# A change to a kernel

A Trainium2 kernel in raw Bass. Each change is traced through the code before it is run; then its result is given, and at the end why.

## The inputs

The reference program's inputs, by name, type and shape:

~~~text
x: float32 [2, 512, 128]
ctx_1024: float32 [2, 154, 128]
mask_BxS2_bk0: bool [2, 154]
mask_BxS_ik0: int32 [2, 512]
L0_xattn_Wq: float32 [32, 128]
L0_xattn_bq: float32 [32]
L0_xattn_Wk: float32 [32, 128]
L0_xattn_bk: float32 [32]
L0_xattn_Wo: float32 [128, 1024]
L0_xattn_bo: float32 [128]
L0_ffn_ln1_w: float32 [128]
L0_ffn_ln1_b: float32 [128]
L0_ffn_ln2_w: float32 [128]
L0_ffn_ln2_b: float32 [128]
L0_ffn_conv_w: float32 [128, 1, 3]
L0_ffn_attn_w: float32 [128, 384]
L0_ffn_proj_w: float32 [128, 128]
L0_ffn_router_w: float32 [128, 4]
L0_ffn_expert_wv: float32 [4, 128, 1024]
L0_ffn_expert_proj: float32 [4, 512, 128]
L1_xattn_Wq: float32 [128, 1024]
L1_xattn_Wkv: float32 [128, 2048]
L1_xattn_Wout: float32 [1024, 128]
L1_xattn_bout: float32 [128]
L1_ffn_Win: float32 [128, 64]
L1_ffn_bin_: float32 [64]
L1_ffn_W1: float32 [64, 16]
L1_ffn_b1: float32 [64, 16]
L1_ffn_W2: float32 [64, 16]
L1_ffn_b2: float32 [64]
L1_ffn_Wout: float32 [64, 128]
L1_ffn_bout: float32 [128]
~~~

## The kernel

This version passes the check below. Parts that the changes do not touch are left out, as marked.

~~~python
from contextlib import ExitStack
import numpy as np
import concourse.bass as bass
from concourse import mybir
F32 = mybir.dt.float32
BF16 = mybir.dt.bfloat16
I32 = mybir.dt.int32
U8 = mybir.dt.uint8
ALU = mybir.AluOpType
ACT = mybir.ActivationFunctionType
AX = mybir.AxisListType
P = 128
B, T, D = 2, 512, 128
QT = T // P
NT = B * QT
KEYS = 154
KM, KR = 128, 26
KPAD = 160
HA, HDA = 8, 4
HB, HDB = 16, 8
HC, HDC = 16, 64
GH = 8
BANK_HEADS = ((0, 3), (3, 6), (6, 8))
UW = GH * KEYS
BLK = GH + GH // 4
E, FF = 4, 512
FC = FF // P
SLOTS = QT + E - 1
NS = B * SLOTS
NEG = -1.0e30
EPS = 1.0e-5
MASK_NEG = 1.0e6
M1 = 64
ROWS = 96
SPLIT = 9 * HDB
SHIFT = SPLIT + 3
HG = 4
(V_LN1W, V_LN1B, V_LN2W, V_LN2B, V_CONV, V_W1, V_B1, V_W2, V_BIN, V_B2, V_BQ, V_BK, V_HM) = (
    0, 1, 2, 3, 4, 7, 15, 23, 31, 32, 33, 34, 35)
V_N = 43
R_BO, R_BOUT1, R_BOUT2, R_RANK, R_N = 0, 1, 2, 3, 4
class Own:
    def __init__(self, eng, sem):
        self.eng, self.sem, self.n = eng, sem, 0
    def __call__(self, ins):
        ins.then_inc(self.sem, 1)
        self.n += 1
    def wait(self):
        self.eng.wait_ge(self.sem, self.n)
class Carve:
    def __init__(self, tensor):
        self.t, self.at = tensor, 0
    def f32(self, cols, rows=P):
        a = self.t[0:rows, self.at:self.at + cols]
        self.at += cols
        return a
    def bf16(self, cols, rows=P):
        return self.f32(cols // 2, rows).bitcast(BF16)
def program(nc, t_in, out):
    ctx = ExitStack()
    with ctx:
        def sb(name, shape, dt=F32):
            return ctx.enter_context(nc.sbuf_tensor(name, shape, dt))
        def sem(name):
            return ctx.enter_context(nc.semaphore(name))
        X = sb("X", [P, NT, D])
        U = sb("U", [P, NT, D])
        XN = sb("XN", [P, NT, D])
        XT = sb("XT", [P, B, T])
        HT = sb("HT", [P, B, T + 2])
# ... lines 71 to 115 left out
        WW = sb("WW", [P, GH, D])
# ... lines 117 to 137 left out
        BIGW = 22000
# ... lines 139 to 141 left out
        PN = [c.f32(BLK * P) for _ in range(2)]
        PT = [c.f32(BLK * P).rearrange("p (n q) -> p n q", n=BLK) for _ in range(2)]
# ... lines 144 to 148 left out
        KTA = c.f32(B * KEYS, HA * HDA).rearrange("p (b k) -> p b k", b=B)
# ... lines 150 to 179 left out
        G = c.f32(2 * FF).rearrange("p (r f) -> p r f", r=2)
        GT = c.f32(2 * FC * P).rearrange("p (r f t) -> p r f t", r=2, f=FC)
        YS = c.f32(B * SLOTS * D).rearrange("p (b s d) -> p b s d", b=B, s=SLOTS)
        assert c.at <= 2 * HB * T
        c.at = 2 * HB * T + 8 * T
        XS = c.f32(SLOTS * D).rearrange("p (s d) -> p s d", s=SLOTS)
        assert c.at <= BIGW, c.at
        XST = [HC2[:].rearrange("p b t -> p (b t)"), HT[:].rearrange("p b t -> p (b t)")]
# ... lines 188 to 190 left out
        RJ = c.f32(GH * B * T).rearrange("p (j t) -> p j t", j=GH)
        inner = c.f32(2 * B * T).rearrange("p (r t) -> p r t", r=2)
        assert c.at <= BIGW, c.at
        PS = ctx.enter_context(nc.psum_tensor("PS", [P, 8, 512], F32))
        scr_qk = nc.dram_tensor("scr_qk", (B, 2, SPLIT, HB, T), BF16, kind="Internal").ap()
        scr_x = [nc.dram_tensor(f"scr_x{b}", (SLOTS * P, D), F32, kind="Internal").ap() for b in range(B)]
        scr_y = [nc.dram_tensor(f"scr_y{b}", (SLOTS * P, D), F32, kind="Internal").ap() for b in range(B)]
        scr_m = nc.dram_tensor("scr_m", (B, 3, HB * QT * P), BF16, kind="Internal").ap()
        F_UNIT = (3, 6, 9)
        F_QKV = (14,30)
        F_LN = 26
        F_LATE = 32
        def prec_jobs():
            for c in range(HC // 2 + 1):
                if c < HC // 2:
                    yield "k", c, 2
                    yield "v", c, 1
                if c >= 1:
                    yield "kk", 2 * c - 2, 1
                    yield "kk", 2 * c - 1, 1
                if c >= 2 and c % 2 == 0:
                    for b in range(B):
                        yield "vw", (c // 2 - 1, b), 1
                        yield "vr", (c // 2 - 1, b), 1
        PREC = list(prec_jobs())
        def fold_bank(n):
            return n % 3 if n < F_LATE else 6 + n % 2
        for b in range(B):
            PREC.insert(F_QKV[b], ("xv", b, 1))
        N_PREC = sum(j[2] for j in PREC)
# ... lines 221 to 226 left out
        LNS = ("a", "u", "b", "m", "c", "d")
# ... lines 228 to 256 left out
        m_ready = [sem(f"m_ready{b}") for b in range(B)]
        st_mm, st_exp, av_step, yg_ready = sem("st_mm"), sem("st_exp"), sem("av_step"), sem("yg_ready")
        y_turned, y_norm, yT_mm, yT_ready, proj_mm, attn_added = (sem(n) for n in (
            "y_turned", "y_norm", "yT_mm", "yT_ready", "proj_mm", "attn_added"))
        logit_mm, routed = sem("logit_mm"), sem("routed")
        chosen_ready, rank_mm, placed = sem("chosen_ready"), sem("rank_mm"), sem("placed")
        slots_zeroed = sem("slots_zeroed")
        scattered = [sem(f"scattered{b}") for b in range(B)]
        slots_loaded = [sem(f"slots_loaded{b}") for b in range(B)]
        slots_stored = [sem(f"slots_stored{b}") for b in range(B)]
        gathered = [sem(f"gathered{b}") for b in range(B)]
        slot_turned, slot_T = sem("slot_turned"), sem("slot_T")
        hid_mm, gate_ready, g_ready, g_turned, gT_ready, moe_mm, y_ready, moe_added = (sem(n) for n in (
            "hid_mm", "gate_ready", "g_ready", "g_turned", "gT_ready", "moe_mm", "y_ready", "moe_added"))
        cb_mm, cb_ready, b2_ready, inner_ready, ww_ready = (sem(n) for n in (
            "cb_mm", "cb_ready", "b2_ready", "inner_ready", "ww_ready"))
        s_in_mm, s_in_ready, relu_ready, ffn_mm, ffn_added = (sem(n) for n in (
            "s_in_mm", "s_in_ready", "relu_ready", "ffn_mm", "ffn_added"))
        stored = sem("stored")
        own_dve = sem("own_dve")
        UNITS = {"A": NT, "C": 2 * NT}
        PER = {"A": 1, "C": 2}
        LN_BANK = 7
        R_AT, R_COLS = 64, (QT + 1) * E
        Z_EARLY, Z_WOUT, Z_SLOT, Z_ALL = 8, 9, 11, 18 + SLOTS
        PARTS = ((0, QT), (QT, NT - 1), (NT - 1, NT))
        S_BANK = (7, 1, 0)
        PIECES = (((0, 2), 2), ((2, 4), 3), ((7, 8), 6), ((4, 6), 4), ((6, 7), 5))
        PART_PIECES = ((0, 1), (3, 4), (2,))
        LAST = 2
        J_JOIN = GH - 2
        J_FIRST = 2
        J_EARLY1 = 4
        J_EARLY = 6
        J_SUM = 6
        Y_BANK = (4, 5, 6, 4)
        M_TURN = 32 + 2
        M_MERGE = 32+10
        S_MAX = (64 - M_MERGE) // 2
        S_TAIL = 17
        S_LN = 21
        S_RANK = 24
        SLOT_PARTS = ((0, QT), (QT, SLOTS))
        N_YT, N_PROJ, N_LNM, N_LOGIT, N_RANK, N_LNC = 0, 1, 3, 3, 4, SLOTS + 4
        U_LNC, U_LND = 7, 2 * QT + 6
        PREA = ([("kk", 0, k) for k in range(3)] + [("vw", 0, k) for k in range(2)] + [("kk", 1, k) for k in range(3)]
                + [("vr", 0, 0)] + [("vw", 1, k) for k in range(2)] + [("vr", 1, 0)])
        def max_parts(m):
            if m < M_MERGE:
                return [((0, 1), 2 * (m % 3), s_mm, s_max, m + 1)]
            k = 2 * (m - M_MERGE)
            return [((j,), 5 + (k + j) % 3, s1_mm, s1_max, k + j + 1) for j in range(2)]
        def av_bank(b, g):
            return 4 + g % 2 if b else 4
        ident = cst[:, 0, :]
        identb, mask_qk, mask_kq = cstb[:, 0, :], cstb[:, 1, :], cstb[:, 2, :]
        block = ctx.enter_context(nc.Block())
        @block.sync
        def _(sp):
# ... lines 316 to 342 left out
            for b in range(B):
                sp.dma_start(scr_x[b].rearrange("(s p) d -> p s d", p=P),
                             zrow[:].unsqueeze(1).to_broadcast([P, SLOTS, D])).then_inc(slots_zeroed, 16)
            for j in range(2):
                sp.dma_start(win2[:, 64 * j:64 * j + 64], i["D_Win"]).then_inc(ld_d, 16)
# ... lines 348 to 374 left out
            for b in range(B):
                sp.wait_ge(scattered[b], 16 * QT)
                if b:
                    sp.wait_ge(slot_turned, len(SLOT_PARTS) * b)
                sp.dma_start(XS, scr_x[b].rearrange("(s p) d -> p s d", p=P)).then_inc(slots_loaded[b], 16)
            for b in range(B):
                sp.wait_ge(y_ready, SLOTS * (b + 1))
                sp.dma_start(scr_y[b].rearrange("(s p) d -> p s d", p=P), YS[:, b]).then_inc(slots_stored[b], 16)
            for k, ((lo, hi), _) in enumerate(PIECES):
                sp.wait_ge(ffn_added, k + 1)
                sp.dma_start(out.rearrange("b (t p) d -> p (b t) d", p=P)[:, lo:hi, :], X[:, lo:hi, :]).then_inc(stored, 16)
            sp.wait_ge(stored, 16 * len(PIECES))
        @block.gpsimd
        def _(pool):
# ... lines 389 to 397 left out
            def ln_rsqrt(name, seqs=range(B), tiles=None):
                for b in seqs:
                    pool.wait_ge(ln_var[name], b + 1)
                    s = slice(*(tiles or (b * QT, b * QT + QT)))
                    pool.tensor_tensor(rstd[:, s], ve[:, s], minus_half[:, s], ALU.pow).then_inc(ln_rstd[name], 1)
# ... lines 403 to 419 left out
            pool.iota(fullk[:], [[0, E], [P, QT]], base=0, channel_multiplier=0, allow_small_or_imprecise_dtypes=True).then_inc(zeroed, 1)
            pool.iota(slotk[:], [[1, SLOTS], [0, E - 1]], base=0, channel_multiplier=0, allow_small_or_imprecise_dtypes=True).then_inc(zeroed, 1)
            for s in range(SLOTS):
                pool.memset(slotw[:, s, :], float(E ** s)).then_inc(zeroed, 1)
            for r, base in enumerate((0, -1)):
# ... lines 425 to 428 left out
            pool.memset(kz, 0.0).then_inc(zeroed, 1)
            unit_norms("A", {NT - 1: lambda: ln_rsqrt("u", (0,))})
            ln_rsqrt("b", (0,))
            ln_rsqrt("u", (1,))
# ... lines 433 to 452 left out
            def scatter(b):
                pool.wait_ge(placed, b + 1)
                pool.wait_ge(slots_zeroed, 16 * B)
                for t in range(QT):
                    pool.indirect_dma_start(scr_x[b], bass.IndirectOffsetOnAxis(ap=pos[:, b, t:t + 1], axis=0),
                                            XN[:, QT * b + t, :], None).then_inc(scattered[b], 16)
            def gather(b):
                pool.wait_ge(slots_stored[b], 16)
                for t in range(QT):
                    pool.indirect_dma_start(XN[:, QT * b + t, :], None, scr_y[b],
                                            bass.IndirectOffsetOnAxis(ap=pos[:, b, t:t + 1], axis=0)).then_inc(gathered[b], 16)
            ln_rsqrt("m", (0,))
            scatter(0)
            ln_rsqrt("m", (1,))
            scatter(1)
            gather(0)
            ln_rsqrt("c", (0,))
            pool.wait_ge(ln_rstd["c"], 1)
            pool.wait_ge(hid_mm, NS)
            pool.memset(PN[0][:, GH * P:BLK * P], 0.0).then_inc(zeroedC, 1)
            def second_blocks():
                pool.wait_ge(unit_norm["C"], 2)
                pool.wait_ge(moe_mm, NS)
                pool.memset(PN[1][:, GH * P:BLK * P], 0.0).then_inc(zeroedC, 1)
                pool.wait_ge(zeroedC, 2)
            pool.wait_ge(zeroedC, 1)
            unit_norms("C", {1: second_blocks, 3: lambda: gather(1), 5: lambda: ln_rsqrt("c", (1,)), 2 * QT + 3: lambda: ln_rsqrt("d", (0,))})
            for part in range(1, len(PARTS)):
                ln_rsqrt("d", (part,), PARTS[part])
        @block.vector
        def _(dve):
            own = Own(dve, own_dve)
            tile = lambda n: slice(n, n + 1)
            def ln_stats(name, src, b, ready, tiles=None):
                ready()
                lo, hi = tiles or (b * QT, b * QT + QT)
                for n in range(lo, hi):
                    own(dve.bn_stats(stats[:, n, :], src[:, n, :]))
                own.wait()
                for n in range(lo, hi):
                    own(dve.bn_aggr(mv[:, n, :], stats[:, n, :]))
                own.wait()
                s = slice(lo, hi)
                dve.tensor_scalar(ve[:, s], mv[:, s, 1], EPS, None, ALU.add).then_inc(ln_var[name], 1)
            def ln_apply(name, src, dst, b, tiles=None):
                dve.wait_ge(ln_rstd[name], b + 1)
                for n in range(*(tiles or (b * QT, b * QT + QT))):
                    dve.tensor_scalar(dst[:, n, :], src[:, n, :], mv[:, n, 0:1], rstd[:, tile(n)],
                                      ALU.subtract, ALU.mult).then_inc(ln_norm[name], 1)
# ... lines 502 to 531 left out
            def add_tile(st, n):
                dve.wait_ge(tile_mm[st], n + 1)
                dve.tensor_tensor(X[:, n, :], PS[:, 6, 0:D], X[:, n, :], ALU.add).then_inc(tile_added[st], 1)
            for b in range(B):
                ln_stats("a", X, b, lambda: dve.wait_ge(ld_x[b], 16))
            dve.wait_ge(ld_vec, 16)
            dve.tensor_scalar(bqA, vec[0:32, V_HM:V_HM + HA], vec[0:32, V_BQ:V_BQ + 1], None, ALU.mult).then_inc(bqA_ready, 1)
# ... lines 539 to 543 left out
            def keys_by_head(b):
                dve.tensor_tensor(KzA[0:HA * HDA, b], KTA[:, b:b + 1, :].to_broadcast([32, HA, KEYS]),
                                  vec[0:32, V_HM:V_HM + HA].unsqueeze(2).to_broadcast([32, HA, KEYS]),
                                  ALU.mult).then_inc(kzA_ready, 1)
# ... lines 548 to 562 left out
            def x_plus(b, row):
                s = slice(QT * b, QT * b + QT)
                own(dve.tensor_tensor(X[:, s, :], X[:, s, :], row.unsqueeze(1).to_broadcast([P, QT, D]), ALU.add))
                own.wait()
            def constants():
                dve.wait_ge(ld_rows, 32)
                for b in range(B):
                    x_plus(b, rowv[:, R_BO, :])
                dve.tensor_scalar(beforeb[:], cst[:, 1, :], 0.0, None, ALU.is_lt).then_inc(consts_ready, 1)
                dve.tensor_copy(cstb[:], cst[:]).then_inc(consts_ready, 1)
                own(dve.tensor_copy(rowbias[:], maskx[:]))
                own.wait()
                own(dve.tensor_scalar(rowbias[:], rowbias[:], -1.0, 1.0, ALU.mult, ALU.add))
                own.wait()
                own(dve.tensor_scalar(rowbias[:], rowbias[:], -MASK_NEG, None, ALU.mult))
# ... lines 578 to 581 left out
            def ln_u_stats(b):
                ln_stats("u", X, b, lambda: dve.wait_ge(tile_added["A"], QT * b + QT))
            def ln_b_stats(b):
                ln_apply("u", X, U, b)
                ln_stats("b", U, b, lambda: dve.wait_ge(ln_norm["u"], QT * b + QT))
            def convolve(b):
                dve.wait_ge(ln_T["b"], b + 1)
                dve.wait_ge(zeroed, Z_ALL)
                h = HT[:, b, :]
                o = HC2[:, b, :]
                own(dve.tensor_scalar(o, h[:, 0:T], vec[:, V_CONV:V_CONV + 1], None, ALU.mult))
                own.wait()
                own(dve.scalar_tensor_tensor(o, h[:, 1:T + 1], vec[:, V_CONV + 1:V_CONV + 2], o, ALU.mult, ALU.add))
                own.wait()
                dve.scalar_tensor_tensor(o, h[:, 2:T + 2], vec[:, V_CONV + 2:V_CONV + 3], o,
                                         ALU.mult, ALU.add).then_inc(conv_ready, 1)
            def rotate(b):
                dve.wait_ge(ld_b, 64)
                for s in range(2):
                    dve.wait_ge(qkv_mm, 4 * b + 2 * s + 2)
                    own(dve.tensor_tensor(qk[:, s], PS[:, 3 + 2 * s, :], cossin[:, 0], ALU.mult))
                    own(dve.tensor_tensor(tsin[:, s], PS[:, 4 + 2 * s, :], cossin[:, 1], ALU.mult))
                own.wait()
                dve.tensor_tensor(qk, qk, tsin, ALU.add).then_inc(qk_ready, 1)
            def split_first():
                dve.wait_ge(qk_ready, 1)
                dve.tensor_copy(P3[:, :, 0, :], qk).then_inc(part_ready[0], 1)
                dve.wait_ge(part_ready[0], 1)
                own(dve.tensor_tensor(qk, qk, P3[:, :, 0, :], ALU.subtract))
                own.wait()
                dve.tensor_copy(P3[:, :, 1, :], qk).then_inc(part_ready[0], 1)
                dve.wait_ge(part_ready[0], 2)
                dve.tensor_tensor(P3[:, :, 2, :], qk, P3[:, :, 1, :], ALU.subtract).then_inc(part_ready[0], 1)
# ... lines 615 to 627 left out
            def split_maxima(b):
                dve.wait_ge(m_turned, b + 1)
                mt = PS[0:HB * QT, 6, 0:P]
                own(dve.tensor_scalar(nmf[:, 0], mt, -1.0, None, ALU.mult))
                own.wait()
                own(dve.tensor_copy(nm3[:, b, 0], nmf[:, 0]))
                own.wait()
                own(dve.tensor_tensor(nmf[:, 1], nmf[:, 0], nm3[:, b, 0], ALU.subtract))
                own.wait()
                own(dve.tensor_copy(nm3[:, b, 1], nmf[:, 1]))
                own.wait()
                dve.tensor_tensor(nm3[:, b, 2], nmf[:, 1], nm3[:, b, 1], ALU.subtract).then_inc(m_split, 1)
            def maximum(m):
                b, n = divmod(m, 32)
                hp, qt = divmod(n, QT)
                for heads, bank, mm_done, max_done, count in max_parts(m):
                    k = len(heads)
                    h = 2 * hp + heads[0]
                    dve.wait_ge(mm_done, count)
                    dve.tensor_reduce(mB[:, b, h:h + k, qt], PS[:, bank:bank + k, 0:(qt + 1) * P],
                                      AX.X, ALU.max).then_inc(max_done, 1)
            def copy_outputs(b, groups):
                for g in groups:
                    dve.wait_ge(av_step, QT * (4 * b + g + 1))
                    if b:
                        dve.wait_ge(y_turned, QT * b)
                    dve.tensor_copy(yg[:, g, :], PS[:, av_bank(b, g), :]).then_inc(yg_ready, 1)
            def normalise_outputs(b):
                for qt in range(QT):
                    n = QT * b + qt
                    dve.wait_ge(y_turned, n + 1)
                    yv = PS[:, Y_BANK[qt], :].rearrange("p (h m) -> p h m", h=HB)
                    own(dve.reciprocal(rB[:, n % 2, :].unsqueeze(2), yv[:, :, HDB:HDB + 1]))
                    own.wait()
                    if b:
                        dve.wait_ge(yT_mm, b)
                    dve.tensor_tensor(yn[:, qt].rearrange("p (h d) -> p h d", h=HB), yv[:, :, 0:HDB],
                                      rB[:, n % 2, :].unsqueeze(2).to_broadcast([P, HB, HDB]), ALU.mult).then_inc(y_norm, 1)
            def add_attention(b):
                dve.wait_ge(proj_mm, b + 1)
                s = slice(QT * b, QT * b + QT)
                dve.tensor_tensor(U[:, s, :], PS[:, 5, :].rearrange("p (t d) -> p t d", t=QT), U[:, s, :],
                                  ALU.add).then_inc(attn_added, 1)
            def x_plus_u(b):
                s = slice(QT * b, QT * b + QT)
                own(dve.tensor_tensor(X[:, s, :], X[:, s, :], U[:, s, :], ALU.add))
                own.wait()
            def route(b):
                s = slice(QT * b, QT * b + QT)
                dve.wait_ge(logit_mm, b + 1)
                L = PS[:, 6, b * QT * E:(b + 1) * QT * E].rearrange("p (n e) -> p n e", e=E)
                dve.tensor_copy(lg[:, 0, s], L).then_inc(routed, 1)
                dve.wait_ge(routed, b + 1)
                own(dve.tensor_reduce(mx[:, 0, s], lg[:, 0, s], AX.X, ALU.max))
                own.wait()
                own(dve.tensor_tensor(lg[:, 1, s], lg[:, 0, s], mx[:, 0, s].unsqueeze(2).to_broadcast([P, QT, E]), ALU.is_equal))
                own.wait()
                own(dve.tensor_tensor(lg[:, 2, s], lg[:, 1, s],
                                      rowv[:, R_RANK, 0:QT * E].rearrange("p (n e) -> p n e", e=E), ALU.mult))
                own.wait()
                own(dve.tensor_reduce(mx[:, 1, s], lg[:, 2, s], AX.X, ALU.max))
                own.wait()
                dve.wait_ge(zeroed, Z_ALL)
                dve.tensor_tensor(chosen[:, b, 0:QT], lg[:, 2, s], mx[:, 1, s].unsqueeze(2).to_broadcast([P, QT, E]),
                                  ALU.is_equal).then_inc(chosen_ready, 1)
            def place_rows(b):
                dve.wait_ge(rank_mm, b + 1)
                R = PS[:, 6, R_AT + b * R_COLS:R_AT + (b + 1) * R_COLS].rearrange("p (t e) -> p t e", e=E)
                own(dve.tensor_tensor(over[:], R[:, QT, :].unsqueeze(2).to_broadcast([P, E, QT]), fullk[:], ALU.is_gt))
                own.wait()
                own(dve.scalar_tensor_tensor(sums[:], lower[:], 0.0, over[:].rearrange("p e k -> p (e k)").unsqueeze(1).to_broadcast([P, 2 * E, E * QT]),
                                             ALU.is_lt, ALU.mult))
                own.wait()
                own(dve.tensor_reduce(place[:], sums[:], AX.X, ALU.add))
                own.wait()
                own(dve.scalar_tensor_tensor(rank[:, 0], place[:, 0:E].unsqueeze(1).to_broadcast([P, QT, E]), float(P), R[:, 0:QT, :],
                                             ALU.mult, ALU.add))
                own(dve.tensor_tensor(past[:], place[:, E:2 * E - 1].unsqueeze(1).to_broadcast([P, SLOTS, E - 1]),
                                      slotk[:], ALU.is_le))
                own.wait()
                own(dve.tensor_tensor(rank[:, 1], rank[:, 0], chosen[:, b, 0:QT], ALU.mult))
                own(dve.tensor_tensor(past[:], past[:], slotw[:], ALU.mult))
                own.wait()
                own(dve.tensor_reduce(posf[:], rank[:, 1], AX.X, ALU.add))
                own(dve.tensor_reduce(slot_ef[:], past[:].rearrange("p s e -> p (s e)"), AX.X, ALU.add))
                own.wait()
                own(dve.tensor_copy(slot_e[:, b], slot_ef[:]))
                dve.tensor_copy(pos[:, b], posf[:]).then_inc(placed, 1)
            def fold_last():
                dve.wait_ge(ld_d, 64)
                for j in range(GH):
                    dve.tensor_scalar(WW[:, j, :], wout2[:], vec[:, V_W2 + j:V_W2 + j + 1], None, ALU.mult).then_inc(ww_ready, 1)
                dve.tensor_scalar(b2r[:], ones[0:M1, :], vec[0:M1, V_B2:V_B2 + 1], None, ALU.mult).then_inc(b2_ready, 1)
                dve.wait_ge(cb_mm, 1)
                dve.tensor_tensor(cbias[:], PS[:, LN_BANK, 0:D], rowv[:, R_BOUT2, :], ALU.add).then_inc(cb_ready, 1)
            def ln_m(b):
                ln_stats("m", U, b, lambda: dve.wait_ge(attn_added, b + 1))
                x_plus_u(b)
                dve.wait_ge(v_ready, B)
                ln_apply("m", U, XN, b)
            def gates(n):
                dve.wait_ge(gate_ready, n + 1)
                if n >= 2:
                    dve.wait_ge(g_turned, n - 1)
                dve.tensor_tensor(G[:, n % 2], sg[:, n % 2], PS[:, 2 * (n % 2) + 1, :], ALU.mult).then_inc(g_ready, 1)
            def keep_slot(n):
                b, i = divmod(n, SLOTS)
                dve.wait_ge(moe_mm, n + 1)
                dve.tensor_copy(YS[:, b, i], PS[:, 5, 0:D]).then_inc(y_ready, 1)
            def add_experts(b):
                dve.wait_ge(gathered[b], 16 * QT)
                s = slice(QT * b, QT * b + QT)
                dve.tensor_tensor(X[:, s, :], X[:, s, :], XN[:, s, :], ALU.add).then_inc(moe_added, 1)
            for m in range(M_TURN):
                maximum(m)
# ... lines 743 to 750 left out
                    copy_outputs(0, (step // QT - 1,))
            split_maxima(1)
            copy_outputs(0, range(S_MAX // QT, 4))
            normalise_outputs(0)
            add_attention(0)
            ln_m(0)
            copy_outputs(1, (0,))
            fold_last()
            route(0)
            place_rows(0)
            copy_outputs(1, (1, 2, 3))
            normalise_outputs(1)
            for n in range(NS):
                gates(n)
                if n >= 2:
                    keep_slot(n - 2)
                if n == N_PROJ:
                    add_attention(1)
                    ln_stats("m", U, 1, lambda: dve.wait_ge(attn_added, 2))
                    x_plus_u(1)
                    ln_apply("m", U, XN, 1)
                elif n == N_LOGIT:
                    route(1)
                elif n == N_RANK:
                    place_rows(1)
                elif n == N_LNC:
                    add_experts(0)
                    ln_stats("c", X, 0, lambda: dve.wait_ge(moe_added, 1))
                    ln_apply("c", X, XN, 0)
                    dve.wait_ge(ln_norm["c"], QT)
                    x_plus(0, rowv[:, R_BOUT1, :])
            def ln_c_stats():
                add_experts(1)
                ln_stats("c", X, 1, lambda: dve.wait_ge(moe_added, B))
            def ln_c_second():
                ln_apply("c", X, XN, 1)
                dve.wait_ge(ln_norm["c"], NT)
                x_plus(1, rowv[:, R_BOUT1, :])
            def ln_d_first():
                ln_apply("d", X, XN, 0)
                dve.wait_ge(ln_norm["d"], QT)
                dve.wait_ge(cb_ready, 1)
                x_plus(0, cbias[:])
            units("C", lambda u: rowbias[:, tile(u // 2)], {
                0: lambda: keep_slot(NS - 2),
                1: lambda: keep_slot(NS - 1),
                4: ln_c_stats,
                5: ln_c_second,
                2 * QT + 3: lambda: ln_stats("d", X, 0, lambda: dve.wait_ge(tile_added["C"], QT)),
                2 * QT + 5: ln_d_first})
            def sum_inner(b, js):
                def part(i):
                    i.then_inc(inner_ready, 1)
# ... lines 804 to 817 left out
            def add_last(b):
                for k in PART_PIECES[b]:
                    (lo, hi), bank = PIECES[k]
                    dve.wait_ge(ffn_mm, k + 1)
                    dve.tensor_tensor(X[:, lo:hi, :], PS[:, bank, 0:(hi - lo) * D].rearrange("p (t d) -> p t d", d=D),
                                      X[:, lo:hi, :], ALU.add).then_inc(ffn_added, 1)
            add_tile("C", NT - 2)
            ln_stats("d", X, 1, lambda: dve.wait_ge(tile_added["C"], NT - 1), PARTS[1])
            sum_inner(0, range(1))
            ln_apply("d", X, XN, 1, PARTS[1])
            sum_inner(0, range(1, J_SUM))
            add_tile("C", NT - 1)
            ln_stats("d", X, 2, lambda: dve.wait_ge(tile_added["C"], NT), PARTS[2])
            ln_apply("d", X, XN, 2, PARTS[2])
            sum_inner(0, range(J_SUM, GH))
# ... lines 833 to 840 left out
        def _(act):
            def copy(dst, src, scale=1.0):
                return act.activation(dst, src, ACT.Copy, scale=scale)
            def ln_out(name, dst, w=None, bias=None, seqs=range(B)):
                for b in seqs:
                    act.wait_ge(ln_turned[name], b + 1)
                    if w is None:
                        copy(dst[:, b, :], PS[:, LN_BANK, :]).then_inc(ln_T[name], 1)
                    else:
                        act.activation(dst[:, b, :], PS[:, LN_BANK, :], ACT.Identity,
                                       scale=w, bias=bias).then_inc(ln_T[name], 1)
# ... lines 852 to 868 left out
            def copy_A(m0, m1):
                for m in range(m0, m1):
                    kind, b, k = PREA[m]
                    bank = 3 + m % 3
                    act.wait_ge(preA_mm, 1 + m + 1)
                    if kind == "kk":
                        h0, h1 = BANK_HEADS[k]
                        copy(kkA[:, b, h0 * KEYS:h1 * KEYS], PS[:, bank, 0:(h1 - h0) * KEYS], 0.5).then_inc(preA_act, 1)
                    elif kind == "vw":
                        copy(vwAm[:, b, 512 * k:512 * k + 512], PS[:, bank, :]).then_inc(preA_act, 1)
                    else:
                        copy(vwAr[:, b].rearrange("p g o -> p (g o)"), PS[:, bank, 0:2 * D]).then_inc(preA_act, 1)
# ... lines 881 to 911 left out
            ln_out("a", XT, seqs=(1,))
            units("A", {0: lambda: copy_A(7, 10), 1: lambda: copy_A(10, len(PREA)), NT: lambda: copy_C(0, F_UNIT[0]),
                        NT + 1: lambda: copy_C(F_UNIT[0], F_UNIT[1])})
            ln1 = (vec[:, V_LN1W:V_LN1W + 1], vec[:, V_LN1B:V_LN1B + 1])
            ln_out("b", HT[:, :, 2:T + 2], *ln1, seqs=(0,))
            copy_C(F_UNIT[1], F_LN)
            ln_out("b", HT[:, :, 2:T + 2], *ln1, seqs=(1,))
            copy_C(F_LN, len(PREC))
            act.wait_ge(scr_written[B - 1], 16 * 6)
            def turn_outputs(b):
                act.wait_ge(yT_mm, b + 1)
                copy(yT[:].rearrange("p t q -> p (t q)"), PS[:, LN_BANK, :]).then_inc(yT_ready, 1)
            ln2 = (vec[:, V_LN2W:V_LN2W + 1], vec[:, V_LN2B:V_LN2B + 1])
            def slots_out(b, part):
                lo, hi = SLOT_PARTS[part]
                act.wait_ge(slot_turned, len(SLOT_PARTS) * b + part + 1)
                act.activation(XST[b][:, lo * P:hi * P], PS[:, LN_BANK, 0:(hi - lo) * P], ACT.Identity,
                               scale=ln2[0], bias=ln2[1]).then_inc(slot_T, 1)
            def copy_gates(n):
                act.wait_ge(g_turned, n + 1)
                if n >= 2:
                    act.wait_ge(moe_mm, n - 1)
                copy(GT[:, n % 2].rearrange("p f t -> p (f t)"), PS[:, 4, :]).then_inc(gT_ready, 1)
            for n in range(B * 4 * QT * 2):
                s, pair = divmod(n, 2)
                w = T - P * (s % QT)
                act.wait_ge(st_mm, n + 1)
                if s >= 2:
                    act.wait_ge(av_step, s - 1)
                slot = 4 * (s % 2) + 2 * pair
                act.activation(PTb[:, slot:slot + 2, 0:w], PS[:, 2 * pair:2 * pair + 2, 0:w], ACT.Exp,
                               scale=float(HDB) ** -0.5).then_inc(st_exp, 1)
                if n == 2 * S_TAIL + 1:
                    turn_outputs(0)
                if n == 2 * S_LN + 1:
                    ln_out("m", XT, *ln2, seqs=(0,))
            for part in range(len(SLOT_PARTS)):
                slots_out(0, part)
            for n in range(NS):
                act.wait_ge(hid_mm, n + 1)
                if n >= 2:
                    act.wait_ge(g_ready, n - 1)
                act.activation(sg[:, n % 2], PS[:, 2 * (n % 2), :], ACT.Silu).then_inc(gate_ready, 1)
                if n == N_YT:
                    turn_outputs(1)
                elif n == N_LNM:
                    ln_out("m", XT, *ln2, seqs=(1,))
                if n >= 1:
                    copy_gates(n - 1)
                if n == SLOTS - 1:
                    for part in range(len(SLOT_PARTS)):
                        slots_out(1, part)
                elif n == N_LNC + 1:
                    ln_out("c", XT, seqs=(0,))
            copy_gates(NS - 1)
            def ln_d_out(b):
                lo, hi = PARTS[b]
                act.wait_ge(ln_turned["d"], b + 1)
                copy(XT[:].rearrange("p b t -> p (b t)")[:, lo * P:hi * P], PS[:, LN_BANK, 0:(hi - lo) * P]).then_inc(ln_T["d"], 1)
            def inner_input(b):
                lo, hi = PARTS[b]
                act.wait_ge(s_in_mm, b + 1)
                act.activation(sT[:, lo * P:hi * P], PS[:, S_BANK[b], 0:(hi - lo) * P], ACT.Identity,
                               bias=vec[:, V_BIN:V_BIN + 1]).then_inc(s_in_ready, 1)
                act.wait_ge(s_in_ready, b + 1)
            def inner_units(b, js):
                c = slice(PARTS[b][0] * P, PARTS[b][1] * P)
                for j in js:
                    act.activation(RJ[:, j, c], sT[:, c], ACT.Relu, scale=vec[:, V_W1 + j:V_W1 + j + 1],
                                   bias=vec[:, V_B1 + j:V_B1 + j + 1]).then_inc(relu_ready, 1)
            def first_inner():
                inner_input(0)
                inner_units(0, range(J_FIRST))
            units("C", {U_LNC: lambda: ln_out("c", XT, seqs=(1,)), U_LND: lambda: ln_d_out(0),
                        2 * NT - 1: first_inner, 2 * NT: lambda: inner_units(0, range(J_FIRST, J_EARLY))})
            ln_d_out(1)
            inner_input(1)
# ... lines 989 to 995 left out
        def _(pe):
            def mm(o, lhsT, rhs, start=True, stop=True):
                return pe.matmul(o, lhsT, rhs, start=start, stop=stop)
            def turn(name, src, seqs=range(B)):
                for b in seqs:
                    pe.wait_ge(ln_norm[name], QT * b + QT)
                    if b:
                        pe.wait_ge(ln_T[name], b)
                    for t in range(QT):
                        i = pe.transpose(PS[:, LN_BANK, t * P:t * P + P], src[:, QT * b + t, :], ident)
                    i.then_inc(ln_turned[name], 1)
            def units(st, kk, vwm, vwr, between={}):
                n_u, per = UNITS[st], PER[st]
                for u in range(n_u + 3):
                    if u < n_u:
                        n, hg = divmod(u, per)
                        b, t = divmod(n, QT)
                        if t == 0 and hg == 0:
# ... lines 1014 to 1041 left out
                    if 2 <= u <= n_u + 1:
# ... lines 1043 to 1046 left out
                        elif st == "A":
                            pe.wait_ge(preA_act, len(PREA))
                        else:
                            pe.wait_ge(gT_ready, NS)
                            pe.wait_ge(y_ready, NS)
                        for k in range(BLK):
                            i = pe.transpose(PS[:, 3 + k // 4, (k % 4) * P:(k % 4) * P + P],
# ... lines 1054 to 1130 left out
            def first_gap():
                fold_A(3, 7)
                turn("a", XN, (1,))
                fold_A(7, 10)
            def second_gap():
                fold_C(F_UNIT[0], F_UNIT[1])
                turn("b", XN, (0,))
# ... lines 1138 to 1140 left out
            def queries_keys(b):
                pe.wait_ge(conv_ready, b + 1)
                if b:
                    pe.wait_ge(qk_ready, b)
                else:
                    pe.wait_ge(tile_added["A"], NT)
                for s in range(4):
                    mm(PS[:, 3 + s, :], aqkv[:, s, :], HC2[:, b, :]).then_inc(qkv_mm, 1)
# ... lines 1149 to 1158 left out
            def turn_maxima(b):
                pe.wait_ge(*((s1_max, 2 * (64 - M_MERGE)) if b else (s_max, 32)))
                if b:
                    pe.wait_ge(m_split, b)
                pe.transpose(PS[0:HB * QT, 6, 0:P], mB[:, b].rearrange("p h t -> p (h t)"), ident).then_inc(m_turned, 1)
# ... lines 1164 to 1183 left out
            for m in range(32):
                scores_for_maximum(m)
                if m >= 2 and m % 2 == 0 and late < len(PREC):
                    fold_C(late, late + 1)
                    late += 1
            fold_C(late, len(PREC))
            for m in range(32, M_MERGE):
                scores_for_maximum(m)
# ... lines 1192 to 1194 left out
            def outputs(s):
                bg, kt = divmod(s, QT)
                b, g = divmod(bg, 4)
                pe.wait_ge(st_exp, 2 * s + 2)
                if s == 0:
                    pe.wait_ge(v_ready, B)
                if kt == 0:
# ... lines 1202 to 1205 left out
                    elif bg == 5:
                        pe.wait_ge(attn_added, 1)
                    elif bg >= 6:
                        pe.wait_ge(yg_ready, bg - 1)
# ... lines 1210 to 1212 left out
                i.then_inc(av_step, 1)
            def turn_outputs(b, tiles):
                for qt in tiles:
                    if qt == 0:
                        pe.wait_ge(yg_ready, 4 * b + 4)
                        pe.wait_ge(m_split, B)
                        if b:
                            pe.wait_ge(routed, b)
                    if qt == QT - 1:
                        pe.wait_ge(y_norm, QT * b + 1)
                    for g in range(4):
                        i = pe.transpose(PS[:, Y_BANK[qt], g * P:g * P + P], yg[:, g, qt * P:qt * P + P], ident)
                    i.then_inc(y_turned, 1)
            def turn_normalised(b):
                pe.wait_ge(y_norm, QT * b + QT)
                if b:
                    pe.wait_ge(cb_ready, 1)
                for qt in range(QT):
                    i = pe.transpose(PS[:, LN_BANK, qt * P:qt * P + P], yn[:, qt], ident)
                i.then_inc(yT_mm, 1)
            def project_outputs(b):
                pe.wait_ge(yT_ready, b + 1)
                for qt in range(QT):
                    i = mm(PS[:, 5, qt * P:qt * P + P], yT[:, qt], projw[:])
                i.then_inc(proj_mm, 1)
            def logits(b):
                pe.wait_ge(ln_T["m"], b + 1)
                for t in range(QT):
                    n = QT * b + t
                    i = mm(PS[:, 6, n * E:n * E + E], XT[:, b, t * P:t * P + P], rw[:])
                i.then_inc(logit_mm, 1)
            def rank_rows(b):
                pe.wait_ge(chosen_ready, b + 1)
                R = PS[:, 6, R_AT + b * R_COLS:R_AT + (b + 1) * R_COLS].rearrange("p (t e) -> p t e", e=E)
                mm(R, beforeb[:], chosen[:, b], stop=False)
                for t in range(QT):
                    i = mm(R[:, t + 1:, :], onesb[:], chosen[:, b, t:t + 1, :].to_broadcast([P, QT - t, E]),
                           start=False, stop=t == QT - 1)
                i.then_inc(rank_mm, 1)
            def turn_slots(b, part):
                lo, hi = SLOT_PARTS[part]
                if part == 0:
                    pe.wait_ge(slots_loaded[b], 16)
                    pe.wait_ge(cb_ready, 1)
                    pe.wait_ge(ln_T["m"], b + 1)
                else:
                    pe.wait_ge(slot_T, len(SLOT_PARTS) * b + part)
                for t in range(lo, hi):
                    i = pe.transpose(PS[:, LN_BANK, (t - lo) * P:(t - lo) * P + P], XS[:, t, :], ident)
                i.then_inc(slot_turned, 1)
            slot_of = []
            def load_slots(b):
                pe.wait_ge(placed, b + 1)
                packed = pe.value_load(slot_e[0:1, b, 0:1], min_val=0, max_val=E ** SLOTS - 1)
                for t in range(SLOTS):
                    slot_of.append(pe.snap((packed >> (2 * t)) & (E - 1)))
            for s in range(2 * 16):
                b, step = divmod(s, 16)
                if s == 16:
                    outputs(s - 1)
                if step == 0:
                    pe.wait_ge(ones_ready, 16 * B)
                    pe.wait_ge(m_ready[b], 16)
                g, kt = divmod(step, QT)
                w = T - kt * P
                for pair in range(2):
# ... lines 1279 to 1294 left out
                if s == 16:
                    turn_outputs(0, range(QT))
                    turn_normalised(0)
                elif s == S_TAIL + 1:
# ... lines 1299 to 1303 left out
                    pe.wait_ge(b2_ready, 1)
                    mm(PS[:, LN_BANK, 0:D], b2r[:], wout2[0:M1, :]).then_inc(cb_mm, 1)
                elif s == S_RANK:
                    rank_rows(0)
            outputs(31)
            turn_slots(0, 0)
            turn_outputs(1, range(QT - 1))
            turn_slots(0, 1)
            load_slots(0)
            turn_outputs(1, (QT - 1,))
            wv_flat = wv.rearrange("p e n -> p (e n)")
            pj_flat = pj.rearrange("p e f d -> p (e f d)")
            def hidden(n):
                b, i = divmod(n, SLOTS)
                if n == 0:
                    pe.wait_ge(ld_moe, 32)
                if i == 0:
                    pe.wait_ge(slot_T, len(SLOT_PARTS) * (b + 1))
                if n >= 2:
                    pe.wait_ge(g_ready, n - 1)
                x = XST[b][:, i * P:i * P + P]
                mm(PS[:, 2 * (n % 2), :], x, wv_flat[:, bass.ds(slot_of[n] * (2 * FF), FF)])
                mm(PS[:, 2 * (n % 2) + 1, :], x, wv_flat[:, bass.ds(slot_of[n] * (2 * FF) + FF, FF)]).then_inc(hid_mm, 1)
            def turn_gates(n):
                pe.wait_ge(g_ready, n + 1)
                if n >= 1:
                    pe.wait_ge(gT_ready, n)
                for f in range(FC):
                    i = pe.transpose(PS[:, 4, f * P:f * P + P], G[:, n % 2, f * P:f * P + P], ident)
                i.then_inc(g_turned, 1)
            def project(n):
                pe.wait_ge(gT_ready, n + 1)
                if n >= 1:
                    pe.wait_ge(y_ready, n)
                else:
                    pe.wait_ge(attn_added, B)
                for f in range(FC):
                    i = mm(PS[:, 5, 0:D], GT[:, n % 2, f, :], pj_flat[:, bass.ds(slot_of[n] * (FC * D) + f * D, D)],
                           start=f == 0, stop=f == FC - 1)
                i.then_inc(moe_mm, 1)
            for n in range(NS):
                hidden(n)
                if n == N_YT:
                    turn_normalised(1)
                elif n == N_PROJ:
                    project_outputs(1)
                elif n == N_LNM:
                    turn("m", XN, (1,))
                elif n == N_RANK:
                    rank_rows(1)
                if n >= 1:
                    turn_gates(n - 1)
                if n >= 2:
                    project(n - 2)
                if n == N_LOGIT:
                    logits(1)
                elif n == SLOTS - 1:
                    load_slots(1)
                    for part in range(len(SLOT_PARTS)):
                        turn_slots(1, part)
                elif n == N_LNC + 1:
                    turn("c", XN, (0,))
            pe.wait_ge(g_ready, NS)
            def last_gates():
                turn_gates(NS - 1)
                project(NS - 2)
            def turn_d(b):
                lo, hi = PARTS[b]
                pe.wait_ge(ln_norm["d"], hi)
                if b:
                    pe.wait_ge(ln_T["d"], b)
                    pe.wait_ge(s_in_ready, 1)
                for t in range(hi - lo):
                    i = pe.transpose(PS[:, LN_BANK, t * P:t * P + P], XN[:, lo + t, :], ident)
                i.then_inc(ln_turned["d"], 1)
            def inner_input(b):
                lo, hi = PARTS[b]
                pe.wait_ge(ln_T["d"], b + 1)
                if b == 1:
                    pe.wait_ge(unit_shift["C"], 6 * NT)
                mm(PS[:, S_BANK[b], 0:(hi - lo) * P], win2[:],
                   XT[:].rearrange("p b t -> p (b t)")[:, lo * P:hi * P]).then_inc(s_in_mm, 1)
            def last_outputs(b):
                pe.wait_ge(inner_ready, (GH + 1) * (b + 1))
                for k in PART_PIECES[b]:
                    (lo, hi), bank = PIECES[k]
                    for t in range(lo, hi):
                        i = mm(PS[:, bank, (t - lo) * P:(t - lo) * P + P], inner[:, 0, t * P:t * P + P], wout2[:])
                    i.then_inc(ffn_mm, 1)
            def second_input():
                turn_d(1)
                inner_input(1)
            units("C", kkC, vwCm, vwCr, {
                0: last_gates, 1: lambda: project(NS - 1),
                U_LNC: lambda: turn("c", XN, (1,)), U_LND: lambda: turn_d(0),
                2 * NT - 1: lambda: inner_input(0), 2 * NT + 1: second_input})
            turn_d(2)
            inner_input(2)
# ... lines 1402 to 1409 left out
def _rope():
    f32 = np.float32
    inv = (f32(1.0) / f32(10000.0) ** (np.arange(0, HDB, 2, dtype=f32) / f32(HDB))).astype(f32)
    fr = np.arange(T, dtype=f32)[:, None] * inv[None, :]
    emb = np.concatenate([fr, fr], axis=1)
    sign = np.where(np.arange(HDB) < HDB // 2, -1.0, 1.0).astype(f32)
    cos, sin = np.cos(emb), np.sin(emb) * sign
    return np.ascontiguousarray(np.stack([np.repeat(cos.T, HB, 0), np.repeat(sin.T, HB, 0)], 1), f32)
def _consts():
    i = np.arange(P)
    later = i[None, :] > i[:, None]
    return np.ascontiguousarray(np.stack([np.eye(P), np.where(later, NEG, 0.0), np.where(later.T, NEG, 0.0)], 1), np.float32)
def _layout(a):
# ... lines 1423 to 1438 left out
    rows[R_RANK, 0:NT * E] = np.tile(np.arange(E, 0, -1), NT)
# ... lines 1440 to 1455 left out
def kernel(**inputs):
    import concourse.bacc as bacc
    from concourse.bass_utils import run_bass_kernel_spmd
    arrays = {f"in_{k}": np.ascontiguousarray(v) for k, v in _layout({k: np.asarray(v) for k, v in inputs.items()}).items()}
    nc = bacc.Bacc("TRN2", target_bir_lowering=False, num_devices=1)
    t_in = {k[3:]: nc.dram_tensor(k, a.shape, mybir.dt.from_np(a.dtype), kind="ExternalInput").ap()
            for k, a in arrays.items()}
    out = nc.dram_tensor("out", (B, T, D), F32, kind="ExternalOutput").ap()
    program(nc, t_in, out)
    r = run_bass_kernel_spmd(nc, [arrays], core_ids=[0])
    return r.results[0]["out"]
~~~

## The check

Each version is built for the chip and then run in the instruction-level simulator with its race detector on. The run must end, and the outputs must be finite and agree with the reference within bounds. A version can fail by a data race, a semaphore race, a deadlock, NaN or inf, wrong values, a read of memory that it has not written, or a refusal by the build. The simulator fills memory that was never written with NaN and refuses most reads of bytes that still belong to an earlier tile. The race detector takes semaphore waits and drains, with what follows from them, as order. Queue order serves between TensorE's matmuls and transposes, except in the row-tile case below; on another engine it does not order a compute instruction's write after an earlier compute instruction's read, whatever the distance. It also counts as data races, when nothing orders them, two engines on one PSUM bank and 32-partition quadrant, reads included; two matmuls from different row tiles of one tiling mode into one bank and quadrant; and two Pool instructions in which different Q7 cores both read or both write the same 16 partitions, the cores being counted from each operand's start partition. A wait on an engine's compute instruction covers its earlier compute instructions. Most reads of SBUF or PSUM bytes last written under another tensor's name are refused, padding included.

## Change 1, to the kernel above

~~~diff
--- before.py
+++ after.py
@@ -266,8 +266,8 @@
         slots_stored = [sem(f"slots_stored{b}") for b in range(B)]
         gathered = [sem(f"gathered{b}") for b in range(B)]
         slot_turned, slot_T = sem("slot_turned"), sem("slot_T")
-        hid_mm, gate_ready, g_ready, g_turned, gT_ready, moe_mm, y_ready, moe_added = (sem(n) for n in (
-            "hid_mm", "gate_ready", "g_ready", "g_turned", "gT_ready", "moe_mm", "y_ready", "moe_added"))
+        hid_mm, val_mm, gate_ready, g_ready, g_turned, gT_ready, moe_mm, y_ready, moe_added = (sem(n) for n in (
+            "hid_mm", "val_mm", "gate_ready", "g_ready", "g_turned", "gT_ready", "moe_mm", "y_ready", "moe_added"))
         cb_mm, cb_ready, b2_ready, inner_ready, ww_ready = (sem(n) for n in (
             "cb_mm", "cb_ready", "b2_ready", "inner_ready", "ww_ready"))
         s_in_mm, s_in_ready, relu_ready, ffn_mm, ffn_added = (sem(n) for n in (
@@ -297,7 +297,7 @@
         S_LN = 21
         S_RANK = 24
         SLOT_PARTS = ((0, QT), (QT, SLOTS))
-        N_YT, N_PROJ, N_LNM, N_LOGIT, N_RANK, N_LNC = 0, 1, 3, 3, 4, SLOTS + 4
+        N_LNM, N_RANK, N_LNC = 2, 3, SLOTS + 4
         U_LNC, U_LND = 7, 2 * QT + 6
         PREA = ([("kk", 0, k) for k in range(3)] + [("vw", 0, k) for k in range(2)] + [("kk", 1, k) for k in range(3)]
                 + [("vr", 0, 0)] + [("vw", 1, k) for k in range(2)] + [("vr", 1, 0)])
@@ -468,7 +468,7 @@
             gather(0)
             ln_rsqrt("c", (0,))
             pool.wait_ge(ln_rstd["c"], 1)
-            pool.wait_ge(hid_mm, NS)
+            pool.wait_ge(val_mm, NS)
             pool.memset(PN[0][:, GH * P:BLK * P], 0.0).then_inc(zeroedC, 1)
             def second_blocks():
                 pool.wait_ge(unit_norm["C"], 2)
@@ -727,6 +727,7 @@
                 ln_apply("m", U, XN, b)
             def gates(n):
                 dve.wait_ge(gate_ready, n + 1)
+                dve.wait_ge(val_mm, n + 1)
                 if n >= 2:
                     dve.wait_ge(g_turned, n - 1)
                 dve.tensor_tensor(G[:, n % 2], sg[:, n % 2], PS[:, 2 * (n % 2) + 1, :], ALU.mult).then_inc(g_ready, 1)
@@ -760,16 +761,16 @@
             place_rows(0)
             copy_outputs(1, (1, 2, 3))
             normalise_outputs(1)
+            add_attention(1)
+            ln_stats("m", U, 1, lambda: dve.wait_ge(attn_added, 2))
             for n in range(NS):
                 gates(n)
                 if n >= 2:
                     keep_slot(n - 2)
-                if n == N_PROJ:
-                    add_attention(1)
-                    ln_stats("m", U, 1, lambda: dve.wait_ge(attn_added, 2))
+                if n == 0:
                     x_plus_u(1)
                     ln_apply("m", U, XN, 1)
-                elif n == N_LOGIT:
+                elif n == N_LNM:
                     route(1)
                 elif n == N_RANK:
                     place_rows(1)
@@ -947,14 +948,13 @@
                     ln_out("m", XT, *ln2, seqs=(0,))
             for part in range(len(SLOT_PARTS)):
                 slots_out(0, part)
+            turn_outputs(1)
             for n in range(NS):
                 act.wait_ge(hid_mm, n + 1)
                 if n >= 2:
                     act.wait_ge(g_ready, n - 1)
                 act.activation(sg[:, n % 2], PS[:, 2 * (n % 2), :], ACT.Silu).then_inc(gate_ready, 1)
-                if n == N_YT:
-                    turn_outputs(1)
-                elif n == N_LNM:
+                if n == N_LNM:
                     ln_out("m", XT, *ln2, seqs=(1,))
                 if n >= 1:
                     copy_gates(n - 1)
@@ -1313,7 +1313,7 @@
             turn_outputs(1, (QT - 1,))
             wv_flat = wv.rearrange("p e n -> p (e n)")
             pj_flat = pj.rearrange("p e f d -> p (e f d)")
-            def hidden(n):
+            def gate_half(n):
                 b, i = divmod(n, SLOTS)
                 if n == 0:
                     pe.wait_ge(ld_moe, 32)
@@ -1322,8 +1322,11 @@
                 if n >= 2:
                     pe.wait_ge(g_ready, n - 1)
                 x = XST[b][:, i * P:i * P + P]
-                mm(PS[:, 2 * (n % 2), :], x, wv_flat[:, bass.ds(slot_of[n] * (2 * FF), FF)])
-                mm(PS[:, 2 * (n % 2) + 1, :], x, wv_flat[:, bass.ds(slot_of[n] * (2 * FF) + FF, FF)]).then_inc(hid_mm, 1)
+                mm(PS[:, 2 * (n % 2), :], x, wv_flat[:, bass.ds(slot_of[n] * (2 * FF), FF)]).then_inc(hid_mm, 1)
+            def value_half(n):
+                b, i = divmod(n, SLOTS)
+                x = XST[b][:, i * P:i * P + P]
+                mm(PS[:, 2 * (n % 2) + 1, :], x, wv_flat[:, bass.ds(slot_of[n] * (2 * FF) + FF, FF)]).then_inc(val_mm, 1)
             def turn_gates(n):
                 pe.wait_ge(g_ready, n + 1)
                 if n >= 1:
@@ -1342,12 +1345,13 @@
                            start=f == 0, stop=f == FC - 1)
                 i.then_inc(moe_mm, 1)
             for n in range(NS):
-                hidden(n)
-                if n == N_YT:
+                if n == 0:
                     turn_normalised(1)
-                elif n == N_PROJ:
+                gate_half(n)
+                if n == 0:
                     project_outputs(1)
-                elif n == N_LNM:
+                value_half(n)
+                if n == N_LNM:
                     turn("m", XN, (1,))
                 elif n == N_RANK:
                     rank_rows(1)
@@ -1355,7 +1359,7 @@
                     turn_gates(n - 1)
                 if n >= 2:
                     project(n - 2)
-                if n == N_LOGIT:
+                if n == N_LNM:
                     logits(1)
                 elif n == SLOTS - 1:
                     load_slots(1)
~~~

### Trace

1. Hunks in order, without judgement.
 - Semaphores: `val_mm` joins the tuple, nine names for nine strings.
 - Constants: `N_YT`, `N_PROJ` and `N_LOGIT` go. `N_LNM` becomes 2, `N_RANK` 3, and `N_LNC` stays `SLOTS + 4` = 11.
 - Pool: the wait before the `PN[0]` memset moves from `hid_mm` to `val_mm`, at NS = 14.
 - DVE `gates`: a `val_mm` wait is added.
 - DVE loop: `add_attention(1)` and the "m" statistics of sequence 1 move before it; `x_plus_u(1)` and `ln_apply` move to n = 0; `route(1)` to n = 2; `place_rows(1)` to n = 3.
 - ACT: `turn_outputs(1)` moves before the loop; `ln_out("m")` to n = 2.
 - PE: `hidden` splits into `gate_half` (bank 0 or 2, `hid_mm`) and `value_half` (bank 1 or 3, `val_mm`).
 - PE loop: `turn_normalised(1)` (bank 7) moves before `gate_half(0)`, `project_outputs(1)` (bank 5) between the halves, and `logits(1)` to n = 2.

2. Split of the matmul pair. `gate_half(n)` keeps `ld_moe`, `slot_T` and, for n >= 2, `g_ready >= n - 1`. `value_half(n)` has no wait of its own. Does it overwrite a bank that DVE still reads? For n = 2 it writes bank 1, last read by `gates(0)`, which posts `g_ready` 1; `gate_half(2)` waited for that on the same PE queue. For n = 7, bank 3 was read by `gates(5)`, `g_ready` 6, which is the wait. For n = 13 the wait is 12, `gates(11)`. For n = 0 and 1 the banks are 0 to 3, last read by the Exp activations; `slot_T >= 2` comes from ACT after all of them. Closed by `pe.wait_ge(slot_T, len(SLOT_PARTS) * (b + 1))`.

3. Readers of the split pair. ACT Silu reads only bank 0 or 2 after `hid_mm`. DVE multiplies `sg` with bank 1 or 3 after `gate_ready` and now `val_mm`, both n + 1. One increment per trip is made on each semaphore, so NS = 14 is the final count of each, and Pool's new wait covers the later of the two matmuls. Closed by `dve.wait_ge(val_mm, n + 1)`.

4. Circular waits at n = 0. PE `turn_normalised(1)` wants `y_norm >= 8` and `cb_ready >= 1`; DVE reaches both before `add_attention(1)`, its `normalise_outputs(1)` needing `y_turned` up to 8, which PE posts earlier. ACT finishes `slots_out(0, 1)`, then `turn_outputs(1)` wants `yT_mm >= 2`, posted by that PE step. PE `gate_half(0)` wants `slot_T` 2, which ACT posts before `turn_outputs(1)`. `project_outputs(1)` then gets `yT_ready` 2 and posts `proj_mm` 2, which releases DVE; `value_half(0)` follows and DVE's `gates(0)` gets both counts. No cycle here.

5. Trips n = 2 and 3. PE at n = 2 passes `g_ready >= 1`, and `turn("m")` wants `ln_norm["m"] >= 8`, which DVE makes in trip 0, Pool's `ln_rstd` following `ln_var`. ACT at n = 2 does Silu, then `ln_out`, then `copy_gates(1)`. PE does `turn_gates(1)` (`g_ready` 2, `gT_ready` 1 from ACT trip 1), `project(0)` and `logits(1)` (`ln_T["m"]` 2). DVE trip 2 does `gates(2)`, `keep_slot(0)` and `route(1)`. PE trip 3 does the halves and `rank_rows(1)` with `chosen_ready` 2. DVE trip 3 does `gates(3)`, then `keep_slot(1)`, wanting `moe_mm` 2 from `project(1)`, which PE issues after the ranking, then `place_rows(1)`. At n = 6 `load_slots(1)` finds `placed` 2. The last trip, 13, has only the ordinary waits. No deadlock is found.

6. Bank 5 and bank 6. `project_outputs(1)` writes bank 5; earlier readers are the `normalise_outputs(1)` read for qt = 1 and the `copy_outputs` reads before it. `y_norm >= 8`, waited in `turn_normalised(1)`, covers them, since a wait on an engine's compute instruction covers its earlier compute instructions. `project(0)` later waits `attn_added >= 2`. Bank 6 takes the logits after the same `y_norm` wait. Closed.

7. Bank 7, LN_BANK, at `turn_normalised(1)`. Which reader had it last? PE `turn_slots(0, 1)` waits `slot_T >= 1`, so the read of part 0 is over; it transposes three tiles, slots 4 to 6, into bank 7 columns 0 to 383 and posts `slot_turned` 2. ACT `slots_out(0, 1)` waits `slot_turned >= 2`, reads `PS[:, LN_BANK, 0:(hi - lo) * P]` with hi - lo = 3, and posts `slot_T` 2. Must PE see `slot_T` 2 before it writes bank 7 again?

8. Before the change, `hidden(0)` ran first and, with i == 0, waited `slot_T >= 2`; the transposes of `yn` followed. After it, `turn_normalised(1)` precedes `gate_half(0)`, the only PE place waiting for count 2. Its waits are `pe.wait_ge(y_norm, QT * b + QT)`, that is 8, and `pe.wait_ge(cb_ready, 1)`. Both are DVE increments. Could they carry ACT's read by another road?

9. Follow the DVE chain to `y_norm` 8. `normalise_outputs(1)` waits `y_turned` 5 to 8 (PE) and `yT_mm >= 1` (PE); `copy_outputs(1, ...)` waits `av_step` and `y_turned`, PE again; `route(0)` and `place_rows(0)` wait on PE and on `zeroed`; `cb_ready` follows `cb_mm`. None waits on `slot_T`. On PE between the two bank-7 writes stand `load_slots(0)` (`placed`, DVE) and `turn_outputs(1, (3,))`, whose `y_norm >= 5` is DVE; neither is posted by ACT after the slot read. All these lines are printed, so no hidden wait enters this stretch. The ACT read and the PE transposes into the same columns of bank 7 are unordered.

10. Consequence. The transposes write columns 0 to 511 on all partitions; the ACT read covers columns 0 to 383. The Trainium skill's PSUM page says TensorE write and ScalarE read of one bank and quadrant at the same time is a `PSUM_COLLISION`, and that the hardware does not arbitrate. The detector takes only semaphore order, so it reports the pair even when the actual times keep them apart. Were the write early, `XST[0]` would also get wrong columns, but that is timing dependent.

11. Remaining places. The ACT `turn_outputs(1)` read of bank 7 is ordered before `turn("m")` at n = 2 by `yT_ready >= 2` in `project_outputs(1)`. The early DVE statistics touch only the `stats`, `mv` and `ve` tiles of sequence 1, with `attn_added >= 2` before the read of `U`. The bodies of `outputs` and `units` are partly left out and do not bear on the finding.

12. Weighing. Deadlock closes, the split itself closes, and operands keep their forms. The one fault is the lost `slot_T >= 2` ahead of `turn_normalised(1)`, present on every schedule because no chain orders the two. The forecast is a data race on PSUM bank 7 between ACT's `slots_out(0, 1)` and PE's transposes of `yn`.

Verdict before the run: it fails with a data race (chance of passing: 4 in 100).

### Result

The version failed with a data race.

~~~text
PsumBankConflict: PSUM bank conflict (core 0): PE WRITE(PS) and the earlier Activation READ(PS) both use PSUM bank 7, partitions 0-31, and nothing orders them: the earlier instruction is Activation instruction #217 and engine PE is only synchronized with Activation instructions through #216.
Prior Instruction I-1975 : ACT Activation wait:S[slot_turned]>=2 out=[dt.float32@HC2_set+512:[[1024, 128], [1, 384]]] in=[dt.float32@PS_set+3584:[[4096, 128], [1, 384]], dt.float32@vec_set+3:[[43, 128], [1, 1]], dt.float32@vec_set+2:[[43, 128], [1, 1]], 0] func=ActivationFunctionType.Identity  update:S[slot_T]++1
Current Instruction I-3761 :  PE Matmult wait:S[cb_ready]>=1 out=[dt.float32@PS_set+3584:[[4096, 128], [1, 128]]] in=[dt.float32@cst_set:[[384, 128], [1, 128]], dt.float32@cw_set+6144:[[7632, 128], [1, 128]]] start_tensor_calc=True stop_tensor_calc=True is_transpose=True tile_size=(128, 128) tile_position=(0, 0) 
~~~

## Trying a fix

Steps 8 and 9 found this fault: PE I-3761 writes bank 7 with only `cb_ready` and `y_norm` waited, while Activation #217, which posts `slot_T` 2, may still read there; PE knows only #216. A repair can supply `slot_T >= 2` before `turn_normalised(1)` transposes.

~~~diff
--- before.py
+++ after.py
@@ -1227,4 +1227,5 @@
                 pe.wait_ge(y_norm, QT * b + QT)
                 if b:
+                    pe.wait_ge(slot_T, len(SLOT_PARTS) * b)
                     pe.wait_ge(cb_ready, 1)
                 for qt in range(QT):
~~~

For b = 1 the new wait asks for `slot_T` 2, so Activation #217 ends before the transposes write bank 7. No cycle arises: `slots_out(0, 1)` needs only `slot_turned` 2, which PE posts earlier, and ACT reaches `turn_outputs(1)` afterwards. Later increments of `slot_T` follow later PE work. The remaining risk is a second fault in left-out lines, such as a `hid_mm` wait that also stood for the value matmul; the printed lines show none. Chance of passing: 91 in 100.

The patched version passed the check.

The passing run confirms that the added `slot_T` wait closes the race and brings no deadlock; the patched version was not run on a chip. The patch cures the fault and adds no more order than bank 7 needs. It gives up only an overlap of the `yn` transposes with ACT's slot read, which bank 7 forbids; the split and the moved steps stay. The printed lines show no other place to mend.

## Why change 1 failed

The rule comes from the check: two engines on one PSUM bank and 32-partition quadrant need an order made by semaphore waits or drains, or by what follows from them. Before the change, `hidden(0)` stood ahead of `turn_normalised(1)`, and its `pe.wait_ge(slot_T, len(SLOT_PARTS) * (b + 1))` gave the transposes that order too. On a chip the result would be at risk whenever the transposes overlap the read or come before it; not run.

The trace in hindsight. The forecast before the run was right, and for the right cause. Steps 7 to 9 decided it and hold; the recount agrees with their columns and counts. Step 10 is too narrow where it says that the detector takes only semaphore order: it takes drains as well, and none stands between these two accesses. Step 9's claim that the stretch is fully printed holds for PE between the two bank-7 writes. The run of the patched version settles, for the simulator, the doubts about a cycle that steps 4 and 5 closed, and shows no race in the split pair or in the early DVE statistics.

To carry over. When a step is moved ahead of one that used to precede it on its engine, list the waits that it inherited from that step, and check the memory and each PSUM bank that it touches against the last conflicting access on another engine and, where queue order does not serve, on its own engine. A wait that covers that access, or a chain of waits that starts after it, or on its own engine an explicit drain, must still stand before the moved step.
